# A change to a kernel

A Trainium2 kernel in raw Bass. Each change is traced through the code before it is run; then its result is given, and at the end why.

## The inputs

The reference program's inputs, by name, type and shape:

~~~text
x: float32 [16, 64, 128]
ctx_1024: float32 [16, 1601, 128]
mask_BxS2_bk0: bool [16, 1601]
L0_xattn_Wq: float32 [128, 1024]
L0_xattn_Wkv: float32 [128, 2048]
L0_xattn_Wo: float32 [1024, 128]
L0_xattn_ln1_w: float32 [128]
L0_xattn_ln1_b: float32 [128]
L0_xattn_ln2_w: float32 [128]
L0_xattn_ln2_b: float32 [128]
L0_attn_norm_w: float32 [128]
L0_attn_norm_b: float32 [128]
L0_attn_W_in: float32 [128, 256]
L0_attn_W_gate: float32 [128, 256]
L0_attn_W_dt: float32 [256, 256]
L0_attn_b_dt: float32 [256]
L0_attn_W_B: float32 [256, 16]
L0_attn_W_C: float32 [256, 16]
L0_attn_A_log: float32 [256, 16]
L0_attn_W_out: float32 [256, 128]
L0_ffn_g1: float32 [128]
L0_ffn_g2: float32 [128]
L0_ffn_Wq: float32 [128, 128]
L0_ffn_Wkc: float32 [32, 128]
L0_ffn_Wvc: float32 [32, 128]
L0_ffn_Wo: float32 [128, 128]
L0_ffn_Wr: float32 [8, 128]
L0_ffn_expert_bias: float32 [8]
L0_ffn_sW1: float32 [128, 128]
L0_ffn_sW2: float32 [128, 128]
L0_ffn_sW3: float32 [128, 128]
L0_ffn_eW1: float32 [8, 128, 128]
L0_ffn_eW2: float32 [8, 128, 128]
L0_ffn_eW3: float32 [8, 128, 128]
L1_xattn_g1: float32 [128]
L1_xattn_b1: float32 [128]
L1_xattn_g2: float32 [128]
L1_xattn_b2: float32 [128]
L1_xattn_Wq: float32 [128, 1024]
L1_xattn_Wkv: float32 [128, 2048]
L1_xattn_Wout: float32 [1024, 128]
L1_attn_in_proj_w: float32 [512, 128]
L1_attn_conv_w: float32 [256, 1, 4]
L1_attn_conv_b: float32 [256]
L1_attn_A_log: float32 [4]
L1_attn_dt_w: float32 [4, 256]
L1_attn_dt_b: float32 [4]
L1_attn_B_w: float32 [256, 256]
L1_attn_C_w: float32 [256, 256]
L1_attn_D: float32 [4]
L1_attn_ln_w: float32 [256]
L1_attn_ln_b: float32 [256]
L1_attn_out_proj_w: float32 [128, 256]
L1_ffn_w_gate: float32 [352, 128]
L1_ffn_w_up: float32 [352, 128]
L1_ffn_w_down: float32 [128, 352]
~~~

## The kernel

This version passes the check below. Parts that the changes do not touch are left out, as marked.

~~~python
from contextlib import ExitStack
import numpy as np
import concourse.bass as bass
from concourse import mybir
F32 = mybir.dt.float32
F16 = mybir.dt.float16
BF16 = mybir.dt.bfloat16
U8 = mybir.dt.uint8
U32 = mybir.dt.uint32
I32 = mybir.dt.int32
ALU = mybir.AluOpType
ACT = mybir.ActivationFunctionType
AX = mybir.AxisListType
P = 128
B, L, D = 16, 64, 128
TOK = B * L
NT = TOK // P
PAIRS = B // 2
S = 1601
CT = S // P
TAIL = S - CT * P
KT = CT + 1
H, DH = 16, 64
INNER = H * DH
HL = H * L
HALF = HL // 2
# ... lines 27 to 32 stand in the diff
    def __init__(self, eng, sem, base=0):
        self.eng, self.sem, self.base, self.n = eng, sem, base, 0
    def mark(self, ins):
        self.n += 1
        return ins.then_inc(self.sem, 1)
# ... lines 38 to 67 left out
    made = glob["sem"](f"{name}_made")
# ... lines 69 to 79 left out
def cross_attention(nc, glob, name, ctx_dram, mask_dram, w_dram):
    masked = mask_dram is not None
    ident, fold, xres = glob["ident"], glob["fold"], glob["xres"]
    with ExitStack() as st:
        def sb(n, shape, dt=F32):
            return st.enter_context(nc.sbuf_tensor(f"{name}_{n}", shape, dt))
# ... lines 86 to 95 stand in the diff
        x_both = [sb(f"x_both{k}", [P, 2, KT, D], F16) for k in range(2)]
        xT_both = [sb(f"xT_both{k}", [P, 2, KT * P], F16) for k in range(2)]
        if not masked:
            raw = [sb(f"raw{k}", [P, KT, D]) for k in range(2)]
            xt = sb("xt", [P, KT, D])
            xstats, xmv = sb("xstats", [P, KT, 6]), sb("xmv", [P, KT, 2])
            xr, xrt, xrv = sb("xr", [P, KT]), sb("xrt", [P, KT]), sb("xrv", [P, KT])
        kept_rows, kept_cols = glob["kept_rows"], glob["kept_cols"]
        vec_in, k_in, v_in, q_in, o_in = sem("vec_in"), sem("k_in"), sem("v_in"), sem("q_in"), sem("o_in")
        raw_in = [sem(f"raw_in{k}") for k in range(2)]
# ... lines 106 to 111 stand in the diff
        slot_psum = [psum[:, 2 * k:2 * k + 2, :].rearrange("p a b -> p (a b)") for k in range(4)]
        def load_raw(sp, n, par, i):
            src = ctx_dram[bass.ds(n, 1), :, :].rearrange("o s d -> (o s) d")
            sp.dma_start(raw[par][:, 0:CT, :], src[0:CT * P, :].rearrange("(p j) d -> p j d", j=CT)).then_inc(raw_in[par], 16)
            sp.dma_start(raw[par][0:TAIL, CT, :], src[CT * P:S, :]).then_inc(raw_in[par], 16)
            sp.dma_start(raw[par][TAIL:P, CT, :], src[S - P:S - TAIL, :]).then_inc(raw_in[par], 16)
        def kept(n):
            return (kept_rows[bass.ds(n, 1), :, :, :, :].rearrange("o p s j d -> (o p) s j d"),
                    kept_cols[bass.ds(n, 1), :, :, :].rearrange("o p s k -> (o p) s k"))
# ... lines 121 to 129 left out
        def context_stats(v, wait, n, par, i, part):
            if part == 0:
# ... lines 132 to 134 left out
            if part < 4:
                for j in range(4 * part, min(4 * part + 4, KT)):
                    steps.mark(v.bn_stats(xstats[:, j, :], raw[par][:, j, :]))
            elif part == 4:
# ... lines 139 to 143 left out
            else:
                steps.wait()
                if part == 5:
                    steps.mark(v.tensor_scalar(xrv[:, :], xmv[:, :, 1:2].rearrange("p t o -> p (t o)"), LN_EPS, None, ALU.add))
                else:
                    steps.mark(rsqrt_step(v, part - 6, xr[:, :], xrv[:, :], xrt[:, :]))
            assert part < STATS_PARTS - 1 or steps.n == NORM_STEPS
        def context_normal(pool, wait, n, par):
# ... lines 152 to 154 left out
            for j in range(KT):
                ins = pool.tensor_scalar(xt[:, j, 0:D - 1], raw[par][:, j, 0:D - 1], xmv[:, j, 0:1], xr[:, j:j + 1],
                                         ALU.subtract, ALU.mult)
# ... lines 158 to 160 left out
        with ExitStack() as pre:
            def tmp(n, shape, dt=F32):
                return pre.enter_context(nc.sbuf_tensor(f"{name}_{n}", shape, dt))
            Wq, Wkv = tmp("Wq", [P, INNER]), tmp("Wkv", [P, 2 * INNER])
            Wo = tmp("Wo", [P, H // 2, D])
            F1, F2 = tmp("F1", [P, D]), tmp("F2", [P, D])
            kf_c, kf_l, vf_c, vf_l = (tmp(n, [P, INNER]) for n in ("kf_c", "kf_l", "vf_c", "vf_l"))
            WqT, kT_c, kT_l, vT_c, vT_l = (tmp(n, [P, H // 2, D]) for n in ("WqT", "kT_c", "kT_l", "vT_c", "vT_l"))
            stats, mv = tmp("stats", [P, NT, 6]), tmp("mv", [P, NT, 2])
# ... lines 170 to 179 stand in the diff
                src = slot_psum[n % 4]
                if n >= 9:
                    return out.rearrange("p (a q) d -> p q a d", q=2), src.rearrange("p (q a d) -> p q a d", q=2, d=D), scale
                return (out[:, :] if n < 4 else out[:, :, :].rearrange("p g d -> p (g d)")), src, scale
            reads = {4: 0, 5: 1, 6: 3, 7: 2, 8: 4, 9: 6, 10: 6, 11: 7, 12: 7, 13: 8, 14: 8, 15: 9, 16: 9}
            STATS_WITH = {n: [(b, part) for part in parts] for n, b, parts in (
# ... lines 186 to 188 left out
            def copied(eng, n):
                if n > 0:
                    eng.wait_ge(prep_act, (n + 1) // 2)
                if n > 1:
                    eng.wait_ge(prep_dve, n // 2)
            with nc.Block() as block:
                @block.sync
                def _(sp):
                    q, kv, o = w_dram["Wq"], w_dram["Wkv"], w_dram["Wo"]
                    for k, n in enumerate(("w1", "b1", "w2", "b2")):
# ... lines 199 to 213 left out
                def _(pe):
                    def item(n, parts):
                        if n >= 4:
                            pe.wait_ge(prep_dve if n % 2 else prep_act, (n - 4) // 2 + 1)
                        w = 1024 // len(parts)
                        for k, (fn, a, b) in enumerate(parts):
                            if len(parts) == 8 and not fn:
                                k = k // 2 + 4 * (k % 2)
                            out = slot_psum[n % 4][:, k * w:(k + 1) * w]
                            ins = pe.transpose(out, a, b) if fn else pe.matmul(out, a, b, start=True, stop=True)
                        ins.then_inc(prep_ready, 1)
                    pe.wait_ge(fold_ready, 1)
                    for n, (f, o) in enumerate(((F1, 0), (F1, INNER), (F2, 0), (F2, INNER))):
# ... lines 227 to 233 left out
                    def heads(n, left, right, at):
# ... lines 235 to 238 left out
                        for h in range(at, at + 8):
                            r = slice(DH * (h % 2), DH * (h % 2) + DH)
                            parts.append((0, left[r, h // 2, :], right[r, h // 2, :]))
                        item(n, parts)
                    for n, (a, b) in enumerate(((WqT, kT_c), (WqT, kT_l), (vT_c, Wo), (vT_l, Wo))):
# ... lines 244 to 246 left out
                    pe.wait_ge(prep_dve, 8)
                    pe.wait_ge(prep_act, 9)
                    for t in range(NT):
                        ins = pe.transpose(slot_psum[0][:, t * P:(t + 1) * P], lat[:, t, :], ident[:, :])
                    ins.then_inc(prep_ready, 1)
                    pe.wait_ge(lat_ready, 2)
                    for t in range(NT):
                        ins = pe.transpose(slot_psum[1][:, t * P:(t + 1) * P], latx[:, t, :], ident[:, :])
                    ins.then_inc(prep_ready, 1)
                @block.scalar
                def _(act):
                    for n in range(0, N_PREP, 2):
# ... lines 259 to 266 stand in the diff
                        pool.memset(xt[:, :, D - 1:D], 1.0).then_inc(ones_ready, 1)
                    pool.wait_ge(lat_ready, 2)
# ... lines 269 to 274 stand in the diff
                @block.vector
                def _(v):
                    steps = Steps(v, dve_steps)
                    for t in range(NT):
                        steps.mark(v.bn_stats(stats[:, t, :], xres[:, t, :]))
# ... lines 280 to 283 left out
                    for f, w, b in ((F1, w1, b1), (F2, w2, b2)):
# ... lines 285 to 287 left out
                    v.tensor_copy(vo_c[:, :, D:D + 1], ident[:, D - 1:D].unsqueeze(1).to_broadcast([P, H, 1]))
                    v.tensor_copy(vo_l[:, :, D:D + 1], ident[:, D - 1:D].unsqueeze(1).to_broadcast([P, H, 1])).then_inc(fold_ready, 1)
                    twice_normal(v, steps, mv, roots, rt, rv, LN_EPS)
                    for t in range(NT):
                        steps.mark(v.tensor_scalar(lat[:, t, :], xres[:, t, :], mv[:, t, 0:1], r2[:, t:t + 1], ALU.subtract, ALU.mult))
                    steps.wait()
                    v.tensor_copy(latx[:, :, 0:D - 1], lat[:, :, 0:D - 1]).then_inc(lat_ready, 1)
                    v.memset(latx[:, :, D - 1:D], 1.0).then_inc(lat_ready, 1)
                    for n in range(1, N_PREP, 2):
                        v.wait_ge(prep_ready, n + 1)
                        out, src, scale = copy_of(n)
                        v.tensor_scalar(out, src, scale, None, ALU.mult).then_inc(prep_dve, 1)
# ... lines 300 to 308 stand in the diff
    steps.mark(v.tensor_scalar(rv[:, 1, :], var, 1.0 + eps2, LN_EPS * eps2, ALU.mult, ALU.add))
    steps.link(v.tensor_scalar(rv[:, 0, :], var, LN_EPS, None, ALU.add))
# ... lines 311 to 318 stand in the diff
    TAIL2 = TAIL + TAIL % 2
    MAXW = CT * P + TAIL2 + L
    MAX0 = 7 * P
    x_kept, xT_kept, load_x, load_xT, store_x, store_xT, xt_ready, x16_ready = (
        held[k] for k in ("x_kept", "xT_kept", "load_x", "load_xT", "store_x", "store_xT", "xt_ready", "x16_ready"))
    if not masked:
        xt, load_raw = held["xt"], held["load_raw"]
    x_hi, x_lo = ([held["x_both"][k][:, s, :, :] for k in range(2)] for s in range(2))
    xT_hi, xT_lo = ([held["xT_both"][k][:, s, :] for k in range(2)] for s in range(2))
    q_all = [sb(f"q{k}", [P, NC_, 2 * 2 * P], F16) for k in range(2)]
    q_hi, q_lo = ([[q_all[k][:, :, (2 * s + part) * P:(2 * s + part + 1) * P] for k in range(2)] for s in range(2)] for part in range(2))
    latTp = [sb(f"latTp{s}", [P, P], F16) for s in ("hi", "lo")]
    latp = [sb(f"latp{s}", [P, D], F16) for s in ("hi", "lo")]
    RING = 4
    p_hi = [sb(f"p_hi{k}", [P, HALF], F16) for k in range(RING)]
    p_lo = [sb(f"p_lo{k}", [P, HALF], F16) for k in range(RING)]
    sum_c, sum_l = sb("sum_c", [P, H, 2, L]), sb("sum_l", [P, H, 2, L])
    prod, rec = sb("prod", [P, H, D]), sb("rec", [P, H])
    later_q = prod[:, :, :].rearrange("p h d -> p (h d)")
    mx, m8 = sb("mx", [P, NC_, 4]), sb("m8", [P, NC_])
    const_rows = sb("const_rows", [NC_, 2, 2, P], F16)
    shift, shift_rows = sb("shift", [NC_, 2, P]), sb("shift_rows", [NC_, 2, 2, P], F16)
# ... lines 341 to 351 left out
    aux_ready, aux_free, hi_ready = sem("aux_ready"), sem("aux_free"), sem("hi_ready")
# ... lines 353 to 359 left out
    aux = psum[:, 6:8, :].rearrange("p a b -> p (a b)")
    OUT_STEPS = 3 * 2
    SUM_STEPS = H.bit_length()
# ... lines 363 to 417 left out
        def ready(self, item, bank=1):
            return 2 * (base_items(self.i, self.par, self.first, 0) + self.index[item]) + 1 + bank
        def free(self, item, bank=1):
# ... lines 421 to 426 left out
        def ready(self, item, bank=1):
# ... lines 428 to 435 left out
    def every(eng, before, body):
        before(Pre())
        def pair(i, first, last):
# ... lines 439 to 444 left out
    def wait_alone(eng, sem, value):
        if not isinstance(value, int):
            value = eng.to_reg(value)
        eng.wait_ge(held["prep_done"], 2)
        eng.wait_ge(sem, value)
    def keys_part(a, bank, aux, x):
        at, w = a * 1024 + 512 * bank, min(4, KT - 8 * a - 4 * bank) * P
        return x[:, at:at + w], aux[:, 512 * bank:512 * bank + w]
    def queries_part(a, bank, aux, q, k):
        src = aux[:, 512 * bank:512 * bank + 512].rearrange("p (c h k l) -> p c h k l", h=2, k=2, l=L)[:, :, :, k, :]
# ... lines 455 to 457 left out
        else:
            dst = q[:, (a // 2) * HL + c * P:(a // 2) * HL + (c + NC_ // 4) * P].rearrange("p (c h l) -> p c h l", h=2, l=L)
# ... lines 460 to 463 left out
    def out_heads(k):
        return list(range(6 * k, min(6 * k + 6, H)))
# ... lines 466 to 469 left out
    def add_heads(eng, steps):
        n = H
# ... lines 472 to 474 left out
    with nc.Block() as block:
        @block.sync
        def _(sp):
            def load_mask(n, par):
                sp.dma_start(mrow[par][:, :], mask_dram[bass.ds(n, 1), :].to_broadcast([P, S])).then_inc(mask_in[par], 16)
                one = mask_dram[bass.ds(n, 1), :].rearrange("o s -> (o s)")
# ... lines 481 to 484 left out
            def rows(at):
                if at.npar == 0:
                    sp.wait_ge(aux_free, at.free(("q", Q_ITEMS - 1)))
                else:
                    sp.wait_ge(later_q_used, LATER_PARTS * (at.i + 1))
                sp.dma_start(const_rows[:, :, :, :].rearrange("c s h k -> c (s h k)"), row_of(q_all[at.npar])).then_inc(const_in, 16)
                sp.wait_ge(shift_ready, at.n + 1)
                sp.dma_start(row_of(q_all[at.npar]), shift_rows[:, :, :, :].rearrange("c s h k -> c (s h k)")).then_inc(shift_in, 16)
            def before(at):
# ... lines 494 to 496 left out
                rows(at)
                if not masked:
                    keep(at)
            def keep(at):
                sp.wait_ge(x16_ready, at.n + 1)
                store_x(sp, at.n, at.npar)
                sp.wait_ge(aux_free, at.free(("x", X_ITEMS - 1)))
                store_xT(sp, at.n, at.npar)
            def body(at):
                if at.has_next2:
                    if masked:
                        wait_alone(sp, bcol_ready, at.b + 1)
                        load_mask(at.b + 2, at.par)
                    else:
# ... lines 511 to 519 stand in the diff
                    sp.wait_ge(pv_done, at.half + 2 * KT)
                    load_x(sp, at.b + 2, at.par)
            every(sp, before, body)
            if not masked:
                for k in range(2):
# ... lines 525 to 527 left out
        def _(pe):
# ... lines 529 to 543 left out
            def products(u, at):
                j, r = u // 2, u % RING
                pe.wait_ge(p_lo_ready, at.half + u + 1)
                if j == KT:
                    rows = slice(L * at.par, L * at.par + L)
                    out, v_hi, v_lo, start, stop = aux[:, (u % 2) * HALF:(u % 2) * HALF + HALF], latp[0][rows, :], latp[1][rows, :], True, True
                else:
                    rows = slice(0, P if j < CT else TAIL)
                    out, v_hi, v_lo = acc[u % 2], x_hi[at.par][rows, j, :], x_lo[at.par][rows, j, :]
# ... lines 553 to 560 left out
                pe.matmul(out, v_hi, p_hi[r][rows, :], start=start, stop=False)
                pe.matmul(out, v_hi, p_lo[r][rows, :], start=False, stop=False)
                pe.matmul(out, v_lo, p_hi[r][rows, :], start=False, stop=stop).then_inc(pv_done, 1)
            def outputs(a, at):
                for j, h in enumerate(out_heads(a)):
                    pe.matmul(out_place(j, at), sum_c[:, h, :, :].rearrange("p a l -> p (a l)"), vo_c[:, h, :], start=True, stop=False)
                    ins = pe.matmul(out_place(j, at), sum_l[:, h, :, :].rearrange("p a l -> p (a l)"), vo_l[:, h, :], start=False, stop=True)
                return ins
            def aux_item(at, item):
                kind, a = item
                aux = at.place(item)
                def free(bank):
                    n = at.before(item, bank)
                    if n is not None:
                        pe.wait_ge(aux_free, n)
                if kind == "x":
                    if a == 0:
                        pe.wait_ge(xt_ready, at.n + 1)
                    for bank in range(2):
                        free(bank)
                        for j in range(8 * a + 4 * bank, min(8 * a + 4 * bank + 4, KT)):
                            ins = pe.transpose(aux[:, (j % 8) * P:(j % 8 + 1) * P], xt[:, j, :], ident[:, :])
                        ins.then_inc(aux_ready, 1)
                    return
                if kind == "q":
                    for bank in range(2):
# ... lines 587 to 594 stand in the diff
                    if a == 0:
                        pe.wait_ge(hi_ready, at.n * HI_PARTS + (HI_PARTS if at.npar == 0 else 4 + X_PARTS))
                        if masked:
                            pe.wait_ge(xT_kept[at.npar], (at.ni + 1) * 16)
                    if a == NC_ and at.npar == 1:
                        pe.wait_ge(hi_ready, (at.n + 1) * HI_PARTS)
                    lhs = q_hi[0][at.npar][:, a // 2, :]
                    start, end = ((0, MAX0), (MAX0, CT * P + TAIL2))[a % 2]
                    for bank in range(2):
# ... lines 604 to 606 left out
                        ins = pe.matmul(aux[:, 512 * bank:512 * bank + w], lhs, xT_hi[at.npar][:, k:k + w], start=True, stop=True)
                        if a % 2 == 1 and bank == 1:
                            ins = pe.matmul(aux[:, 512 + w:512 + w + L], q_hi[1][at.npar][:, a // 2, :],
                                            latT_hi[:, bass.ds(at.n * L, L)], start=True, stop=True)
# ... lines 611 to 613 left out
                if kind == "turn":
                    pe.wait_ge(m_ready, at.n + 1)
                    ins = pe.transpose(aux[0:NC_, 0:P], m8[:, :], ident[:, :])
                elif kind == "out":
                    ins = outputs(a, aux)
# ... lines 619 to 624 left out
            def body(at):
                for u in range(STEPS):
# ... lines 627 to 635 left out
                    if u == LAST - 1:
                        pe.wait_ge(aux_free, at.free(("lat", 0)) - 2)
# ... lines 638 to 642 left out
            pe.wait_ge(aux_free, 2 * k)
# ... lines 644 to 646 left out
        def _(act):
            def parts(at, item):
# ... lines 649 to 653 left out
                    if not at.first:
                        act.wait_ge(sum_steps, at.i * SUM_STEPS)
                if kind == "x" and a == 0 and not (isinstance(at.ni, int) and at.ni == 0):
                    act.wait_ge(xT_kept[at.npar], at.ni * 16)
                for bank in range(2):
# ... lines 659 to 667 stand in the diff
            def later_high(s, half):
                dst, src = later_part(s, q_hi, half)
                act.activation(dst, src, ACT.Copy).then_inc(hi_ready, 2)
            def probabilities(u, at):
                j, r = u // 2, u % RING
                rows = slice(L * at.par, L * at.par + L) if j == KT else slice(0, P if j < CT else TAIL)
                bias = {"bias": bcol[at.par][rows, j:j + 1]} if masked and j < KT else {}
# ... lines 675 to 679 left out
                act.activation(p_hi[r][rows, :], score[r][rows, :], ACT.Exp, scale=SCORE_UNIT, **bias).then_inc(p_hi_ready, 1)
                act.activation(score[r][rows, :], score[r][rows, :], ACT.Exp, scale=SCORE_UNIT, **bias).then_inc(p32_ready, 1)
            def latents_sums(done, par):
                act.wait_ge(pv_done, done)
                act.activation(sum_l[:, :, par, :], aux.rearrange("p (h l) -> p h l", l=L), ACT.Copy).then_inc(aux_free, 2)
# ... lines 685 to 687 left out
            def body(at):
# ... lines 689 to 697 left out
                for k in range(2):
                    ins = act.activation(sum_c[:, 8 * k:8 * k + 8, at.par, :], acc[k].rearrange("p (h l) -> p h l", l=L), ACT.Copy)
# ... lines 700 to 703 left out
        def _(pool):
            def halves(n, par, i):
# ... lines 706 to 710 left out
                pool.tensor_tensor(x_lo[par][:, :, :], xt[:, :, :], x_hi[par][:, :, :], ALU.subtract).then_inc(x16_ready, 1)
            def low(whole, lo, hi):
                return pool.tensor_tensor(lo, whole, hi, ALU.subtract)
            def later_low(at, half):
                for s in range(2):
                    wait_alone(pool, hi_ready, at.n * HI_PARTS + half * (4 + X_PARTS) + 2 * (s + 1))
                    lo, whole = later_part(s, q_lo, half)
                    hi, _ = later_part(s, q_hi, half)
                    low(whole, lo, hi).then_inc(later_q_used, 1)
# ... lines 720 to 728 left out
            def pair(i):
# ... lines 730 to 733 left out
            def outputs(pair, free):
                steps = Steps(pool, sum_steps, pair * SUM_STEPS)
                pool.wait_ge(aux_free, free)
# ... lines 737 to 740 left out
            def before(at):
# ... lines 742 to 749 left out
                pair(0)
            def body(at):
# ... lines 752 to 770 left out
                if at.par == 1 and at.has_next:
                    wait_alone(pool, pv_done, at.half + STEPS)
                    pair(at.i + 1)
            every(pool, before, body)
        @block.vector
        def _(v):
# ... lines 777 to 781 left out
            def consume(at, item):
                kind, a = item
                aux = at.place(item)
                if kind == "x":
                    for bank in range(2):
                        v.wait_ge(hi_ready, at.n * HI_PARTS + 2 * a + bank + 1 + (8 if at.npar == 0 else 4))
                        (hi, src), (lo, _) = (keys_part(a, bank, aux, x[at.npar]) for x in (xT_hi, xT_lo))
                        v.tensor_tensor(lo, src, hi, ALU.subtract).then_inc(aux_free, 1)
                if kind == "q":
# ... lines 791 to 797 stand in the diff
                    c = a // 2
                    for bank in range(2):
                        w0 = MAX0 * (a % 2) + 512 * bank
                        w = min(512, (MAX0, MAXW)[a % 2] - w0)
                        src, m = aux[:, 512 * bank:512 * bank + w], mx[:, c, 2 * (a % 2) + bank:2 * (a % 2) + bank + 1]
                        if masked:
                            if isinstance(at, Pre):
                                v.wait_ge(aux_free, at.free(item, bank) - 2)
# ... lines 806 to 810 left out
                        ins.then_inc(aux_free, 1)
# ... lines 812 to 815 left out
                    if a == 2 * NC_ - 1:
                        v.wait_ge(aux_free, at.free(item))
                        v.tensor_reduce(m8[:, :], mx[:, :, :], AX.X, ALU.max).then_inc(m_ready, 1)
                elif kind == "turn":
# ... lines 820 to 823 left out
                    turned = aux[0:NC_, 0:P].unsqueeze(1).to_broadcast([NC_, 2, P])
                    v.tensor_tensor(shift_rows[:, :, 0, :], shift[:, :, :], turned, ALU.subtract)
                    v.tensor_tensor(shift[:, :, :], shift[:, :, :], turned, ALU.subtract).then_inc(aux_free, 2)
                    v.wait_ge(aux_free, at.free(item))
                    v.tensor_tensor(shift_rows[:, :, 1, :], shift[:, :, :], shift_rows[:, :, 0, :], ALU.subtract).then_inc(shift_ready, 1)
            def project(a, at, ready, pair, used=None):
                steps = Steps(v, out_steps, pair * OUT_STEPS + 2 * a)
# ... lines 831 to 833 left out
                if a == 0 and not (isinstance(pair, int) and pair == 0):
                    v.wait_ge(sum_steps, pair * SUM_STEPS)
# ... lines 836 to 846 left out
                ins.then_inc(aux_free, 2)
            def before(at):
                for item in at.index:
                    consume(at, item)
                    if item == ("q", Q_ITEMS - 1) and not masked:
                        for part in range(4, STATS_PARTS):
                            context_stats(v, wait_alone, 1, 1, 0, part)
            def body(at):
                for u in range(STEPS):
                    j, r = u // 2, u % RING
                    rows = slice(L * at.par, L * at.par + L) if j == KT else slice(0, P if j < CT else TAIL)
                    v.wait_ge(p32_ready, at.half + u + 1)
                    v.tensor_tensor(p_lo[r][rows, :], score[r][rows, :], p_hi[r][rows, :], ALU.subtract).then_inc(p_lo_ready, 1)
                    soon, later = stats_parts(u) if at.has_next2 and not masked else ((), ())
                    for part in soon:
                        context_stats(v, wait_alone, at.b + 2, at.par, at.i + 1, part)
# ... lines 863 to 867 left out
                    for part in later:
                        context_stats(v, wait_alone, at.b + 2, at.par, at.i + 1, part)
# ... lines 870 to 873 left out
            v.wait_ge(aux_free, 2 * (k + OUT_ITEMS))
# ... lines 875 to 885 left out
def selective_scan(nc, glob, w):
# ... lines 887 to 892 left out
    with ExitStack() as st:
        def sb(n, shape, dt=F32):
            return st.enter_context(nc.sbuf_tensor(f"{name}_{n}", shape, dt))
        def sem(n):
            return glob["sem"](f"{name}_{n}")
        psum = st.enter_context(nc.psum_tensor(f"{name}_psum", [P, 8, 512], F32))
# ... lines 899 to 945 left out
        with nc.Block() as block:
            @block.sync
            def _(sp):
# ... lines 949 to 961 left out
                for s in range(N):
                    if s > 1:
                        sp.wait_ge(read_ready, (s - 1) * KH)
                    if s % 2 == 0 and s + 2 < N:
                        if s:
                            sp.wait_ge(drive_p_ready, s // 2)
                        sp.dma_start(b_wide[:, :], bc_dram[s + 2:s + 3, :].to_broadcast([P, TOK])).then_inc(b_in, 16)
                    sp.dma_start(c_row[s % 2][:, :], bc_dram[N + s:N + s + 1, :].to_broadcast([P, TOK])).then_inc(c_in[s % 2], 16)
# ... lines 970 to 987 left out
            def _(pe):
# ... lines 989 to 1015 left out
                def rows(o):
                    if o.first:
                        pe.wait_ge(pick_ready, 1)
                        pe.wait_ge(bc_ready, 1)
                        pe.wait_ge(dt_exp, 2)
                    else:
                        pe.wait_ge(drive_ready, o.drives())
                    product(b_row, [(pick[:, o.s, :], bc)], b_ready)
# ... lines 1024 to 1050 left out
            def _(act):
                act.activation(pick[:, :, :], ident[0:2 * N, 0:N].unsqueeze(2).to_broadcast([2 * N, N, P]), ACT.Copy).then_inc(pick_ready, 1)
                act.wait_ge(in_turned, 1)
                act.activation(W_inT[:, :], slot[2][:, 0:DI], ACT.Copy).then_inc(inT_ready, 1)
# ... lines 1055 to 1057 left out
                act.activation(W_fold[:, :], slot[3][:, 0:WIDE], ACT.Copy).then_inc(fold_ready, 1)
                act.wait_ge(vec_in, 48)
                act.wait_ge(turned, 1)
                act.activation(xnT[:, :], slot[0], ACT.Identity, scale=vec[:, 0:1], bias=vec[:, 1:2]).then_inc(xnT_ready, 1)
                for k in range(KH):
                    act.wait_ge(dt_made, k + 1)
                    act.activation(dt[k][:, :], slot[1 + k], ACT.Exp, bias=b_dt[:, k:k + 1]).then_inc(dt_exp, 1)
                act.wait_ge(bc_made, 1)
                act.activation(bc[:, :], slot[3][0:2 * N, :], ACT.Copy).then_inc(bc_ready, 1)
                for k in range(KH):
                    act.wait_ge(dt_exp, k + 1)
                    act.activation(dt[k][:, :], dt[k][:, :], ACT.Ln, bias=1.0).then_inc(dt_ln, 1)
                act.wait_ge(A_ready, 3)
                act.wait_ge(bc_ready, 1)
                def body(o):
                    for k in range(KH):
                        if o.first:
                            act.wait_ge(dt_ready, k + 1)
                        for c in range(HALVES):
                            if not (o.first and k == 0):
                                act.wait_ge(state_ready, o.states(k, c - 1))
                            act.activation(decay[c], dt[k][:, half(c)], ACT.Exp, scale=A[:, k, o.s:o.s + 1]).then_inc(decay_ready, 1)
                    if o.first:
                        for k in range(KH):
                            act.wait_ge(gate_made, k + 1)
                            act.activation(gate[k][:, :], slot[k], ACT.Copy).then_inc(gate_copied, 1)
# ... lines 1084 to 1088 left out
            def _(v):
# ... lines 1090 to 1100 left out
                for k in range(KH):
# ... lines 1102 to 1106 left out
                    v.memset(dt[k][:, :].rearrange("p (b l) -> p b l", l=L)[:, :, 0:1], 1e30).then_inc(dt_ready, 1)
# ... lines 1108 to 1138 left out
def expert_block(nc, glob, w):
# ... lines 1140 to 1143 left out
    GT = 4
    GROUPS = NT // GT
    WR = DK + NE
    WT_ITEMS = [range(0, UP)] + [range(k, min(k + 8, NW)) for k in range(UP, NW, 8)]
    with ExitStack() as st:
        def sb(n, shape, dt=F32):
            return st.enter_context(nc.sbuf_tensor(f"{name}_{n}", shape, dt))
        def sem(n):
            return glob["sem"](f"{name}_{n}")
        psum = st.enter_context(nc.psum_tensor(f"{name}_psum", [P, 8, 512], F32))
# ... lines 1154 to 1186 left out
        with nc.Block() as block:
# ... lines 1188 to 1208 left out
            def _(pe):
# ... lines 1210 to 1214 left out
                def weights(n, dst):
                    for k, j in enumerate(WT_ITEMS[n]):
                        rows = WR if j == VR else P
# ... lines 1218 to 1308 left out
            def _(act):
                def weights(n, src):
                    items = WT_ITEMS[n]
                    act.wait_ge(wt_made, n + 1)
                    if n == 0:
                        act.activation(WT[:, 0:VR, :].rearrange("p j d -> p (j d)"), src[:, 0:VR * P], ACT.Copy)
                        act.activation(WT[:, VR, 0:WR], src[:, VR * P:VR * P + WR], ACT.Copy)
                        act.activation(WT[:, O, :], src[:, O * P:(O + 1) * P], ACT.Copy).then_inc(wt_ready, 1)
                    else:
                        act.activation(WT[:, items[0]:items[-1] + 1, :].rearrange("p j d -> p (j d)"), src[:, 0:len(items) * P], ACT.Copy).then_inc(wt_ready, 1)
                def exps(g):
                    act.wait_ge(less_ready, g + 1)
                    act.activation(less[g][:, :, :, :], less[g][:, :, :, :], ACT.Exp, scale=float(1.0 / np.sqrt(np.float32(DK)))).then_inc(exp_ready, 1)
                weights(0, slot[0])
                act.wait_ge(turned, 1)
                act.activation(nxT[:, :], slot[1], ACT.Copy, scale=vec[:, 0:1]).then_inc(nxT_ready, 1)
                act.wait_ge(q_made, 1)
                act.activation(qT[:, :], slot[2], ACT.Copy).then_inc(q_ready, 1)
                act.wait_ge(v_made, 1)
                act.activation(vals[:, :, :, :].rearrange("p t b d -> p (t b d)"), slot[2][:, 0:2 * NT * DK], ACT.Copy).then_inc(v_ready, 1)
# ... lines 1329 to 1334 left out
                act.activation(probsT[0][:, :, :, :].rearrange("p t k c -> p (t k c)"), slot[0], ACT.Copy).then_inc(pT_ready, 1)
                for g in range(GROUPS):
                    act.wait_ge(ho_made, g + 1)
                    act.activation(heads_outT[g][:, :], psum[:, 4 + g, :], ACT.Copy).then_inc(ho_ready, 1)
                act.wait_ge(xf_turned, 1)
                act.activation(xfT[:, :], slot[0], ACT.Copy, scale=vec[:, 1:2]).then_inc(xfT_ready, 1)
# ... lines 1341 to 1351 left out
            def _(v):
# ... lines 1353 to 1364 left out
                for g in range(GROUPS):
                    steps.link(v.tensor_reduce(mxs[g][:, :, :], scores(g), AX.X, ALU.max))
                    v.tensor_tensor(less[g][:, :, :, :], scores(g), mxs[g][:, :, :].unsqueeze(3).to_broadcast(blocks), ALU.subtract).then_inc(less_ready, 1)
# ... lines 1368 to 1374 left out
                for g in range(GROUPS):
                    v.wait_ge(o_made, g + 1)
                    part = u[:, g * GT:(g + 1) * GT, :].rearrange("p t d -> p (t d)")
                    v.tensor_tensor(part, part, psum[:, 6 + g, :], ALU.add).then_inc(x1_ready, 1)
# ... lines 1379 to 1415 left out
                v.tensor_tensor(lg[:, :, :], lg[:, :, :], col[0][:, :].unsqueeze(2).to_broadcast(wide), ALU.subtract).then_inc(rw_less, 1)
# ... lines 1417 to 1425 left out
                v.tensor_tensor(col[0][:, :], best[:, :, 1], best[:, :, 0], ALU.subtract).then_inc(top_less, 1)
# ... lines 1427 to 1446 left out
def three_parts(v, steps, src, parts, rest, high, ready):
    v.wait_ge(high, 1)
# ... lines 1449 to 1454 left out
        ins = steps.mark(v.tensor_copy(parts[r, :], rest[r, :]))
# ... lines 1456 to 1459 left out
def state_space_block(nc, glob, w):
# ... lines 1461 to 1467 left out
    with ExitStack() as st:
        def sb(n, shape, dt=F32):
            return st.enter_context(nc.sbuf_tensor(f"{name}_{n}", shape, dt))
        def sem(n):
            return glob["sem"](f"{name}_{n}")
        psum = st.enter_context(nc.psum_tensor(f"{name}_psum", [P, 8, 512], F32))
# ... lines 1474 to 1478 left out
        until, after, unseen = sb("until", [P, P]), sb("after", [P, P]), sb("unseen", [P, P])
# ... lines 1480 to 1504 left out
        with nc.Block() as block:
# ... lines 1506 to 1520 left out
            def _(pool):
# ... lines 1522 to 1529 left out
                pool.memset(unseen[0:L, L:P], -1e30).then_inc(masks_ready, 1)
                pool.wait_ge(xtok_ready, 2)
                pool.wait_ge(vectors_in, VECTORS_IN)
                pool.tensor_tensor(xskip[:, :, :, :],
                                   xtok[:, :, :, :], skip[:, :].unsqueeze(1).unsqueeze(3).to_broadcast([P, NT, NH, L]), ALU.mult).then_inc(skip_ready, 1)
# ... lines 1535 to 1632 left out
            def _(act):
# ... lines 1634 to 1636 left out
                act.activation(WT[:, 0:6, :].rearrange("p j d -> p (j d)"), slot[0][:, 0:6 * P], ACT.Copy).then_inc(wt_ready, 1)
                act.activation(dtwT[:, :, :].rearrange("p k h -> p (k h)"), slot[0][:, 6 * P:6 * P + KH * NH], ACT.Copy).then_inc(wt_ready, 1)
                act.wait_ge(turned, 1)
                act.activation(uT[:, :], slot[2], ACT.Copy).then_inc(uT_ready, 1)
                for k in range(KH):
                    act.wait_ge(conv_ready, k + 1)
                    act.activation(xs[k][:, :], xc[k][:, :], ACT.Silu, bias=conv_b[:, k:k + 1]).then_inc(xs_ready, 1)
# ... lines 1644 to 1647 left out
                act.activation(bT[0][:, :], slot[3], ACT.Copy).then_inc(bc_ready_a, 1)
                act.wait_ge(c_made, 1)
                act.activation(cT[0][:, :], slot[1], ACT.Copy).then_inc(bc_ready_a, 1)
# ... lines 1651 to 1653 left out
                act.activation(dneg[:, :, :], dneg[:, :, :], ACT.Ln, bias=1.0).then_inc(dt_ln, 1)
                for g in range(2):
                    act.wait_ge(xtok_made, g + 1)
                    act.activation(xtok[:, 4 * g:4 * g + 4, :, :].rearrange("p t h c -> p (t h c)"), slot[g], ACT.Copy).then_inc(xtok_ready, 1)
# ... lines 1658 to 1662 left out
                for k in range(KH):
                    act.wait_ge(y_turned, k + 1)
                    act.activation(yl[k][:, :], slot[2 + k], ACT.Identity, scale=ln_w[:, k:k + 1], bias=ln_b[:, k:k + 1]).then_inc(yl_ready, 1)
# ... lines 1666 to 1749 left out
    steps.link(v.tensor_reduce(scale, x, AX.X, ALU.max, apply_absolute_value=True))
# ... lines 1751 to 1759 left out
def fp4_block(nc, glob, w):
    name, ident, xres = "fp4", glob["ident"], glob["xres"]
    I, BLOCK = 352, 16
# ... lines 1763 to 1766 left out
    GT = NT // GROUPS
    WB = (2 * IT * D + I) // BLOCK
    HB = GT * I // BLOCK
    DOWN = 2 * IT * D
    with ExitStack() as st:
        def sb(n, shape, dt=F32):
            return st.enter_context(nc.sbuf_tensor(f"{name}_{n}", shape, dt))
        def sem(n):
            return glob["sem"](f"{name}_{n}")
        psum = st.enter_context(nc.psum_tensor(f"{name}_psum", [P, 8, 512], F32))
# ... lines 1777 to 1783 left out
        scale, rinv = sb("scale", [P, max(WB, HB)]), sb("rinv", [P, max(WB, HB)])
# ... lines 1785 to 1791 left out
        with nc.Block() as block:
# ... lines 1793 to 1851 left out
            def _(act):
                act.wait_ge(u_turned, 1)
                act.activation(uT[:, :], slot[2], ACT.Copy).then_inc(uT_ready, 1)
                act.wait_ge(w_turned, 3)
                act.activation(gateT[:, :], psum[:, 0, 0:I], ACT.Copy).then_inc(w_out, 1)
                act.activation(upT[:, :], psum[:, 1, 0:I], ACT.Copy).then_inc(w_out, 1)
# ... lines 1858 to 1865 left out
                for t in range(NT):
# ... lines 1867 to 1870 left out
                    act.activation(hT[t % 2][0:REST, IT - 1, :], psum[0:REST, 4 + t % 2, (IT - 1) * P:IT * P], ACT.Copy).then_inc(hT_ready, 1)
# ... lines 1872 to 1901 left out
        glob = {"sem": lambda n: taken.append(nc.alloc_semaphore(n)) or taken[-1]}
# ... lines 1903 to 1908 left out
        x_in, x_out = glob["sem"]("x_in"), glob["sem"]("x_out")
# ... lines 1910 to 1947 left out
    arrays, ins = {}, {}
# ... lines 1949 to 1951 left out
        ins[name] = nc.dram_tensor(f"in_{name}", a.shape, mybir.dt.from_np(a.dtype), kind="ExternalInput").ap()
# ... lines 1953 to 1956 left out
~~~

## The check

Each version is built for the chip and then run in the instruction-level simulator with its race detector on. The run must end, and the outputs must be finite and agree with the reference within bounds. A version can fail by a data race, a semaphore race, a deadlock, NaN or inf, wrong values, a read of memory that it has not written, or a refusal by the build. The simulator fills memory that was never written with NaN and refuses most reads of bytes that still belong to an earlier tile. The race detector takes semaphore waits and drains, with what follows from them, as order. Queue order serves between TensorE's matmuls and transposes, except in the row-tile case below; on another engine it does not order a compute instruction's write after an earlier compute instruction's read, whatever the distance. It also counts as data races, when nothing orders them, two engines on one PSUM bank and 32-partition quadrant, reads included; two matmuls from different row tiles of one tiling mode into one bank and quadrant; and two Pool instructions in which different Q7 cores both read or both write the same 16 partitions, the cores being counted from each operand's start partition. A wait on an engine's compute instruction covers its earlier compute instructions. Most reads of SBUF or PSUM bytes last written under another tensor's name are refused, padding included.

## Change 1, to the kernel above

~~~diff
--- before.py
+++ after.py
@@ -27,6 +27,7 @@
 STEPS = 2 * (KT + 1)
 BIG = 3.0e38
 SCORE_UNIT = 4.0
+Q_UNIT = DH ** -0.5 / SCORE_UNIT
 LN_EPS = 1e-5
 RMS_EPS = 1e-6
 class Steps:
@@ -86,10 +87,10 @@
         def sem(n):
             return glob["sem"](f"{name}_{n}")
         psum = st.enter_context(nc.psum_tensor(f"{name}_psum", [P, 8, 512], F32))
-        lnT = sb("lnT", [P, TOK])
+        lnT_hi, lnT_lo = sb("lnT_hi", [P, TOK], F16), sb("lnT_lo", [P, TOK], F16)
         latT_hi, latT_lo = sb("latT_hi", [P, TOK], F16), sb("latT_lo", [P, TOK], F16)
         lat_hi, lat_lo = sb("lat_hi", [P, NT, D], F16), sb("lat_lo", [P, NT, D], F16)
-        qk_c, qk_l = sb("qk_c", [P, H, D]), sb("qk_l", [P, H, D])
+        qk_hi, qk_lo = ([sb(f"qk_{part}{s}", [P, H, D], F16) for s in range(2)] for part in ("hi", "lo"))
         vo_c, vo_l = sb("vo_c", [P, H, D + 1]), sb("vo_l", [P, H, D + 1])
         vec = sb("vec", [P, 4])
         w1, b1, w2, b2 = (vec[:, k:k + 1] for k in range(4))
@@ -106,6 +107,7 @@
         prep_ready, prep_act, prep_dve = sem("prep_ready"), sem("prep_act"), sem("prep_dve")
         fold_ready, lat_ready, dve_steps = sem("fold_ready"), sem("lat_ready"), sem("dve_steps")
         latT_hi_ready, lat16_ready, prep_done = sem("latT_hi_ready"), sem("lat16_ready"), sem("prep_done")
+        qk_hi_ready, lnT_hi_ready, lnT_ready = sem("qk_hi_ready"), sem("lnT_hi_ready"), sem("lnT_ready")
         x_kept, xT_kept = ([sem(f"{n}{k}") for k in range(2)] for n in ("x_kept", "xT_kept"))
         norm_steps = sem("norm_steps")
         xt_ready, x16_ready, ones_ready = sem("xt_ready"), sem("x16_ready"), sem("ones_ready")
@@ -170,10 +172,11 @@
             roots, rt, rv = (tmp(n, [P, 2, NT]) for n in ("roots", "rt", "rv"))
             r2 = roots[:, 1, :]
             lat, latx = tmp("lat", [P, NT, D]), tmp("latx", [P, NT, D])
+            qk_c, qk_l, lnT = tmp("qk_c", [P, H, D]), tmp("qk_l", [P, H, D]), tmp("lnT", [P, TOK])
             N_PREP = 17
             copies = [(kf_c, 1.0), (vf_c, 1.0), (kf_l, 1.0), (vf_l, 1.0),
                       (WqT, 1.0), (kT_c, 1.0), (kT_l, 1.0), (vT_c, 1.0), (vT_l, 1.0)]
-            copies += [(x[:, k:k + 8, 0:D], s) for x, s in ((qk_c, DH ** -0.5 / SCORE_UNIT), (qk_l, DH ** -0.5 / SCORE_UNIT), (vo_c, 1.0), (vo_l, 1.0))
+            copies += [(x[:, k:k + 8, 0:D], s) for x, s in ((qk_c, 1.0), (qk_l, 1.0), (vo_c, 1.0), (vo_l, 1.0))
                        for k in (0, 8)]
             def copy_of(n):
                 out, scale = copies[n]
@@ -259,8 +262,14 @@
                         act.wait_ge(prep_ready, n + 1)
                         out, src, scale = copy_of(n)
                         act.activation(out, src, ACT.Copy, scale=scale).then_inc(prep_act, 1)
+                    for s, whole in enumerate((qk_c, qk_l)):
+                        act.wait_ge(prep_act, 6 + s)
+                        act.wait_ge(prep_dve, 5 + s)
+                        act.activation(qk_hi[s][:, :, :], whole[:, :, :], ACT.Copy).then_inc(qk_hi_ready, 1)
                     act.wait_ge(prep_ready, N_PREP + 2)
                     act.activation(latT_hi[:, :], slot_psum[1], ACT.Copy).then_inc(latT_hi_ready, 1)
+                    act.wait_ge(lnT_ready, 1)
+                    act.activation(lnT_hi[:, :], lnT[:, :], ACT.Copy).then_inc(lnT_hi_ready, 1)
                 @block.gpsimd
                 def _(pool):
                     if not masked:
@@ -269,6 +278,9 @@
                     pool.tensor_copy(lat_hi[:, :, :], latx[:, :, :]).then_inc(lat16_ready, 1)
                     pool.wait_ge(lat16_ready, 1)
                     pool.tensor_tensor(lat_lo[:, :, :], latx[:, :, :], lat_hi[:, :, :], ALU.subtract).then_inc(lat16_ready, 1)
+                    for s, whole in enumerate((qk_c, qk_l)):
+                        pool.wait_ge(qk_hi_ready, s + 1)
+                        pool.tensor_tensor(qk_lo[s][:, :, :], whole[:, :, :], qk_hi[s][:, :, :], ALU.subtract)
                     if not masked:
                         pool.wait_ge(ones_ready, 1)
                         context_normal(pool, wait_for, 0, 0)
@@ -300,9 +312,11 @@
                         for b, part in STATS_WITH.get(n, ()):
                             context_stats(v, wait_for, b, b, 0, part)
                     v.wait_ge(prep_ready, N_PREP + 1)
-                    v.tensor_scalar(lnT[:, :], slot_psum[0], w2, b2, ALU.mult, ALU.add).then_inc(prep_done, 1)
+                    v.tensor_scalar(lnT[:, :], slot_psum[0], w2, b2, ALU.mult, ALU.add).then_inc(lnT_ready, 1)
                     v.wait_ge(latT_hi_ready, 1)
                     v.tensor_tensor(latT_lo[:, :], slot_psum[1], latT_hi[:, :], ALU.subtract).then_inc(prep_done, 1)
+                    v.wait_ge(lnT_hi_ready, 1)
+                    v.tensor_tensor(lnT_lo[:, :], lnT[:, :], lnT_hi[:, :], ALU.subtract).then_inc(prep_done, 1)
         attention_loop(nc, glob, name, st, sb, sem, psum, locals(), mask_dram, context_stats, context_normal)
 def twice_normal(v, steps, mv, roots, rt, rv, eps2):
     var = mv[:, :, 1:2].rearrange("p t o -> p (t o)")
@@ -311,8 +325,8 @@
     rsqrt(v, steps, *(x[:, :, :].rearrange("p k t -> p (k t)") for x in (roots, rv, rt)))
 def attention_loop(nc, glob, name, st, sb, sem, psum, held, mask_dram, context_stats, context_normal):
     ident, xres = glob["ident"], glob["xres"]
-    lnT, latT_hi, latT_lo, lat_hi, lat_lo, qk_c, qk_l, vo_c, vo_l = (
-        held[k] for k in ("lnT", "latT_hi", "latT_lo", "lat_hi", "lat_lo", "qk_c", "qk_l", "vo_c", "vo_l"))
+    lnT_hi, lnT_lo, latT_hi, latT_lo, lat_hi, lat_lo, qk_hi, qk_lo, vo_c, vo_l = (
+        held[k] for k in ("lnT_hi", "lnT_lo", "latT_hi", "latT_lo", "lat_hi", "lat_lo", "qk_hi", "qk_lo", "vo_c", "vo_l"))
     masked = mask_dram is not None
     KW = KT * P
     NC_ = HL // P
@@ -511,9 +525,9 @@
                         sp.wait_ge(xt_ready, at.b + 1)
                         load_raw(sp, at.b + 2, at.par, at.i + 1)
                 if at.has_next:
+                    rows(at)
                     if not masked:
                         keep(at)
-                    rows(at)
                 if masked and at.has_next2:
                     sp.wait_ge(s_ready, at.half + 2 * KT)
                     load_xT(sp, at.b + 2, at.par)
@@ -587,8 +601,10 @@
                         free(bank)
                         for k in range(H // 4):
                             h = (a % 2) * (H // 2) + bank * (H // 4) + k
-                            ins = pe.matmul(aux[:, 512 * bank + k * P:512 * bank + (k + 1) * P], (qk_c, qk_l)[a // 2][:, h, :],
-                                            lnT[:, bass.ds(at.n * L, 2 * L)], start=True, stop=True)
+                            out, s, pair = aux[:, 512 * bank + k * P:512 * bank + (k + 1) * P], a // 2, bass.ds(at.n * L, 2 * L)
+                            pe.matmul(out, qk_hi[s][:, h, :], lnT_hi[:, pair], start=True, stop=False)
+                            pe.matmul(out, qk_hi[s][:, h, :], lnT_lo[:, pair], start=False, stop=False)
+                            ins = pe.matmul(out, qk_lo[s][:, h, :], lnT_hi[:, pair], start=False, stop=True)
                         ins.then_inc(aux_ready, 1)
                     return
                 if kind == "max":
@@ -659,9 +675,9 @@
                     act.wait_ge(aux_ready, at.ready(item, bank))
                     if kind == "q":
                         later, src = queries_part(a, bank, at.place(item), later_q, 1)
-                        act.activation(later, src, ACT.Copy)
+                        act.activation(later, src, ACT.Copy, scale=Q_UNIT)
                         high, src = queries_part(a, bank, at.place(item), q_hi, 0)
-                        act.activation(high, src, ACT.Copy).then_inc(hi_ready, 1)
+                        act.activation(high, src, ACT.Copy, scale=Q_UNIT).then_inc(hi_ready, 1)
                     else:
                         high, src = keys_part(a, bank, at.place(item), xT_hi[at.npar])
                         act.activation(high, src, ACT.Copy).then_inc(hi_ready, 1)
@@ -791,7 +807,7 @@
                     for bank in range(2):
                         v.wait_ge(hi_ready, at.n * HI_PARTS + 2 * a + bank + 1)
                         (hi, src), (lo, _) = (queries_part(a, bank, aux, q, 0) for q in (q_hi, q_lo))
-                        v.tensor_tensor(lo, src, hi, ALU.subtract).then_inc(aux_free, 1)
+                        v.scalar_tensor_tensor(lo, src, Q_UNIT, hi, ALU.mult, ALU.subtract).then_inc(aux_free, 1)
                 if kind == "max":
                     if masked and a == 0:
                         v.wait_ge(brow_ready, at.n + 1)
~~~

### Trace

1. Hunks in order.
 - `Q_UNIT = DH ** -0.5 / SCORE_UNIT` is added: 0.125 / 4 = 1/32.
 - fp32 `lnT` becomes fp16 `lnT_hi`/`lnT_lo`; `qk_c`/`qk_l` become four fp16 `[P, H, D]` tensors, two each in lists `qk_hi` and `qk_lo`.
 - Semaphores `qk_hi_ready`, `lnT_hi_ready`, `lnT_ready` are added.
 - fp32 `qk_c`, `qk_l`, `lnT` move into the `pre` stack, and the copy scale of items 9 to 12 becomes 1.0.
 - ScalarE in prep gains two `qk_hi` copies and one `lnT_hi` copy.
 - Pool in prep gains two `qk_lo` subtractions with no increment.
 - VectorE's `lnT` now increments `lnT_ready`; a new `lnT_lo` subtraction increments `prep_done`.
 - The unpacking from `held` is renamed.
 - On sync, `rows(at)` moves ahead of `keep(at)` in `body`.
 - The q matmul becomes three fp16 matmuls.
 - ScalarE's q copies take `scale=Q_UNIT`.
 - VectorE's q subtraction becomes `scalar_tensor_tensor`.

2. Space per partition. The lasting part is level: `lnT` 4096 B against 2 × 2048, and `qk` 16384 B against 4 × 4096. The `pre` stack grows by 8192 × 2 + 4096 = 20480 B. The printed `pre` tensors come to roughly 63 KB before this. Those bytes are given back before `attention_loop` allocates its rings, `q_all`, sums and `prod`, which are of similar size. The exact total needs unprinted globals; the printed lasting tensors plus about 83 KB stay well below the usable 208 KiB.

3. Do the `qk_hi` waits name the right copies? Even items go to ScalarE: 0, 2, 4, 6, 8, 10 make item 10 its sixth, and 12 its seventh. Odd items go to VectorE: 1, 3, 5, 7, 9 make item 9 its fifth, and 11 its sixth. `qk_c` is items 9 and 10, `qk_l` items 11 and 12. Hence `prep_act >= 6 + s` and `prep_dve >= 5 + s` cover both halves for s = 0 and 1. ScalarE's wait on its own semaphore also settles its same-engine read-after-write.

4. Can prep deadlock? ScalarE issues the `qk_hi` copies after item 16, so PE's `prep_act` 9 and `prep_dve` 8 are not held by them. VectorE increments `lnT_ready` after the `N_PREP + 1` transpose, then waits for `latT_hi_ready`. ScalarE makes `latT_hi` first, then waits for `lnT_ready`, already on its way. VectorE last waits for `lnT_hi_ready`. Each wait points at something earlier, so there is no cycle. Pool waits for `qk_hi_ready` before `context_normal`; no printed VectorE or ScalarE prep line waits for Pool.

5. Is `lnT_lo` safe? It reads `lnT`, written by VectorE itself. ScalarE waited for `lnT_ready` before `lnT_hi`, and VectorE waits for `lnT_hi_ready`, so the write's completion follows through that chain. `prep_done` gets one increment from `latT_lo` and one from `lnT_lo`: still 2, as `held["prep_done"], 2` asks. Both come from VectorE, in queue order.

6. Pool's `qk_lo` reads `whole`, written by VectorE and ScalarE. `qk_hi_ready >= s + 1` arrives from ScalarE after it waited for both writers, so the reads are ordered. All operands start at partition 0 and lie in SBUF, so each Q7 core keeps its own 16 partitions. Operand dtypes match the existing `lat_lo` instruction.

7. Who orders `qk_lo` before PE's read, given no increment? In the unmasked call Pool goes on to `context_normal`. PE's x item waits `pe.wait_ge(xt_ready, at.n + 1)`; if that increment is made by `context_normal`, the wait covers the earlier Pool instructions, but the q items come before the x items, so it does not order q's reads of `qk_lo`. The exact increment lines are left out. In the masked call `qk_lo[1]` is Pool's last prep instruction, and in both calls the order rests on the end of the first `nc.Block()`. The q item has no printed wait on prep in the old form either, although `lnT` was VectorE's product, and the freed `pre` bytes are reused in the second block. Both arrangements call for a synchronizing block end that also finishes each engine's work. The code of that exit is not printed, so this is the main residual risk.

8. `rows` before `keep`: is a cycle opened? `rows` waits for q's `aux_free` or `later_q_used`, then `shift_ready >= n + 1`. The maxima leading to it read `xT_hi` in SBUF; `pe.wait_ge(xT_kept...)` stands only under `masked`, where `keep` is not called. ScalarE's x wait `xT_kept[at.npar], at.ni * 16` concerns the store two batches earlier, issued in an earlier body. `before` already runs `rows(at)` and then `keep(at)`. The same-batch store is thus not needed for `shift_ready`.

9. Did `rows` rely on the waits inside `keep`? For npar 1, `later_q_used` is incremented by Pool after it waited for ScalarE's `hi_ready`, so both writers of the later q halves are covered. For npar 0, q's `aux_free` comes from VectorE after `hi_ready`. Masked bodies run `rows` with no `keep` in front of it. Nothing is lost.

10. The q matmuls. Contraction is over 128 partitions, the output is 128 fp32 columns, and `pair` spans 2L = 128. Per head: `start=True`, middle, `stop=True`. The next head's start clears the bank's written bits, but the previous group has finished and its data stays; the Trainium skill states that only bits, not data, are cleared. Groups do not interleave, and `aux_ready` is attached to the bank's last matmul.

11. Scale. `later` and `high` both get 1/32 on ScalarE. VectorE computes `src * Q_UNIT - hi`, so hi and lo sum to the scaled q; `later_low` subtracts from the already scaled `later_q`. Multiplying by 1/32 is exact in fp32. The only dropped product is lo·lo, near 2^-22 relative. Unscaled `qk` also keeps the lo parts further from the fp16 subnormals. The values agree.

12. Is `scalar_tensor_tensor` legal here? It has one PSUM input, `src`, and one SBUF input, `hi`, so the limit of one PSUM tensor input on VectorE holds. The scalar is an immediate. `src` has c, h, l with steps 256, 128, 1, which folds to [4, 64]. The Trainium skill does not say how many dimensions this form accepts; a refusal by the build stays possible but unsupported. Its `hi_ready` wait and the `aux_free` count are unchanged, so bank sharing with ScalarE stays ordered.

13. Weighing: every count checks, and no cycle or value error appears. The riskiest new access is PE's read of `qk_lo`, closed by the end of the prep block as far as the printed lines allow; next is the new VectorE form. The forecast is a pass.

Verdict before the run: it passes the check (chance of passing: 77 in 100).

### Result

The version passed the check. It also gave the right result on a Trainium2 chip.

## Why change 1 passed

A near version failed with a data race:

~~~text
PsumBankConflict: PSUM bank conflict (core 0): Activation READ(x0_psum) and the earlier DVE READ(x0_psum) both use PSUM bank 0, partitions 0-31, and nothing orders them: the earlier instruction is DVE instruction #101 and engine Activation is only synchronized with DVE instructions through #100.
[cut]
~~~

From that version to this one:

~~~diff
--- before.py
+++ after.py
@@ -267,8 +267,8 @@
                         act.wait_ge(prep_dve, 5 + s)
                         act.activation(qk_hi[s][:, :, :], whole[:, :, :], ACT.Copy).then_inc(qk_hi_ready, 1)
-                    act.wait_ge(prep_ready, N_PREP + 1)
-                    act.activation(lnT_hi[:, :], slot_psum[0], ACT.Identity, scale=w2, bias=b2).then_inc(lnT_hi_ready, 1)
                     act.wait_ge(prep_ready, N_PREP + 2)
                     act.activation(latT_hi[:, :], slot_psum[1], ACT.Copy).then_inc(latT_hi_ready, 1)
+                    act.wait_ge(lnT_ready, 1)
+                    act.activation(lnT_hi[:, :], lnT[:, :], ACT.Copy).then_inc(lnT_hi_ready, 1)
                 @block.gpsimd
                 def _(pool):
@@ -314,9 +314,8 @@
                     v.wait_ge(prep_ready, N_PREP + 1)
                     v.tensor_scalar(lnT[:, :], slot_psum[0], w2, b2, ALU.mult, ALU.add).then_inc(lnT_ready, 1)
-                    v.wait_ge(lnT_ready, 1)
+                    v.wait_ge(latT_hi_ready, 1)
+                    v.tensor_tensor(latT_lo[:, :], slot_psum[1], latT_hi[:, :], ALU.subtract).then_inc(prep_done, 1)
                     v.wait_ge(lnT_hi_ready, 1)
                     v.tensor_tensor(lnT_lo[:, :], lnT[:, :], lnT_hi[:, :], ALU.subtract).then_inc(prep_done, 1)
-                    v.wait_ge(latT_hi_ready, 1)
-                    v.tensor_tensor(latT_lo[:, :], slot_psum[1], latT_hi[:, :], ALU.subtract).then_inc(prep_done, 1)
         attention_loop(nc, glob, name, st, sb, sem, psum, locals(), mask_dram, context_stats, context_normal)
 def twice_normal(v, steps, mv, roots, rt, rv, eps2):
~~~

One place where this change can break is the prep tail, where `lnT` is computed from `slot_psum[0]`, banks 0 and 1. VectorE reads them in `v.tensor_scalar(lnT[:, :], slot_psum[0], w2, b2, ALU.mult, ALU.add).then_inc(lnT_ready, 1)`.

The near version had ScalarE read the same `slot_psum[0]` for `lnT_hi` after only `act.wait_ge(prep_ready, N_PREP + 1)`. VectorE starts from that same wait, so nothing ordered the two reads. The message reports an Activation READ and an earlier DVE READ on bank 0 and says ScalarE was synchronized only through DVE #100. Instruction #101 is likely the `lnT` line; the message does not name it.

The rule, from the check and the Trainium skill's PSUM page, is that two engines on one bank and quadrant must be ordered, reads included. The page measured this VectorE and ScalarE read pair raising a collision on trn2. The near version itself was not run on a chip.

Here ScalarE waits `act.wait_ge(lnT_ready, 1)` and copies `lnT[:, :]` from SBUF, so it does not touch `slot_psum[0]` at this point. On `slot_psum[1]`, banks 2 and 3, `v.wait_ge(latT_hi_ready, 1)` puts VectorE's read after ScalarE's. The waits follow one order on both engines, so they cannot cycle.

The trace in hindsight. The forecast was right, but the real risk was closed only in part. Steps 4 and 5 quote the deciding waits, `lnT_ready` and `latT_hi_ready`, yet treat them as deadlock and read-after-write matters; no step asks whether both engines read `slot_psum[0]`.

Step 13's "The riskiest new access is PE's read of `qk_lo`" is a judgement that neither run tests; the near run shows only that the source of `lnT_hi` was another risk, which step 13 does not weigh.

Step 8's "issued in an earlier body" misses the first case: at `ni` 1, `npar` 0 the store likely comes from `before`.

Step 7 rests on the unprinted block exit, and step 2 on unprinted globals. The pass settles both for this run, and step 12's operand doubt. The counts in steps 2, 3, 10 and 12 recount correctly.

To carry over. When a result in PSUM is split into high and low parts by ScalarE and VectorE, list both engines' reads of each bank. Each pair on one bank and quadrant must be ordered, for example by a semaphore between them, or one engine can read an SBUF copy; a shared wait on the producer does not order the two readers.
